# Rescheduling the attention loop: second quad's score matmuls, the turn-back of finished values, and their normalisation

A Trainium2 kernel in raw Bass, reviewed for correctness before it was run.

## The reference

~~~python
import numpy as np
import jax
import jax.numpy as jnp
def _softmax(x, axis=-1):
    return jax.nn.softmax(x, axis=axis)
def _gelu(x):
    return jax.nn.gelu(x, approximate=True)
def _silu(x):
    return jax.nn.silu(x)
def _sigmoid(x):
    return jax.nn.sigmoid(x)
def _layernorm(x, axis=-1, eps=1e-05):
    m = jnp.mean(x, axis=axis, keepdims=True)
    v = jnp.var(x, axis=axis, keepdims=True)
    return (x - m) / jnp.sqrt(v + eps)
def _scatter_add(tgt, idx, src, axis=0):
    return tgt.at[idx].add(src)
def _segment_sum(src, seg, n):
    return jax.ops.segment_sum(src, seg, n)
kernel_name = 'mk_adj_ffn_d1_adj_r2_9a0968'
def setup_inputs(seed: int=0):
    np.random.seed(seed)
    _w = jnp.asarray
    def _rec_inputs():
        import jax
        import jax.numpy as jnp
        _gk = jax.random.key(seed)
        x = -0.001547 + 1.001 * jax.random.normal(jax.random.fold_in(_gk, 1), (512, 128), jnp.float32)
        _w = (1.0 + jnp.arange(512, dtype=jnp.float32)) ** (-0.5)
        _w = _w / _w.mean()
        _pij = jnp.clip(0.03125 * _w[:, None] * _w[None, :], 0.0, 1.0)
        _a = jax.random.uniform(jax.random.fold_in(_gk, 2), (512, 512)) < _pij
        adj = _a.astype(jnp.int32)
        return (x, adj)
    x, adj = _rec_inputs()
    def _L0_gnn_setup():
        import jax, jax.numpy as jnp
        import numpy as np
        BT, BN, D, H = (512, 512, 128, 8)
        DH = D // H
        key = jax.random.key(seed)
        ks = jax.random.split(key, 16)
        s = 1.0 / np.sqrt(D)
        return {'h_target': jax.random.normal(ks[0], (BT, D), jnp.float32), 'h_neigh': jax.random.normal(ks[1], (BN, D), jnp.float32), 'adjacency': jax.random.randint(ks[2], (BT, BN), 0, 2, jnp.int32), 'edge_types': jax.random.randint(ks[3], (BT, BN), 0, 2, jnp.int32), 'Wq': jax.random.normal(ks[4], (D, D), jnp.float32) * s, 'bq': jnp.zeros((D,), jnp.float32), 'Wk': jax.random.normal(ks[5], (D, D), jnp.float32) * s, 'bk': jnp.zeros((D,), jnp.float32), 'Wv': jax.random.normal(ks[6], (D, D), jnp.float32) * s, 'bv': jnp.zeros((D,), jnp.float32), 'Wo': jax.random.normal(ks[7], (D, D), jnp.float32) * s, 'bo': jnp.zeros((D,), jnp.float32), 'E': jax.random.normal(ks[8], (2, D), jnp.float32)}
    _L0_gnn_all = _L0_gnn_setup()
    _L0_gnn_in = {k: v for k, v in _L0_gnn_all.items() if k in ('h_neigh', 'Wq', 'bq', 'Wk', 'bk', 'Wv', 'bv', 'Wo', 'bo', 'E')}
    del _L0_gnn_all
    def _L0_ffn_setup():
        import jax, jax.numpy as jnp
        import numpy as np
        INPUT_WIDTH = 128
        DEPTH = 7
        OUTPUT_WIDTH = 128
        N_NODES = 2 ** (DEPTH + 1) - 1
        key = jax.random.key(seed)
        k_x, k_w1, k_w2 = jax.random.split(key, 3)
        init1 = 1.0 / np.sqrt(INPUT_WIDTH)
        x = jax.random.normal(k_x, (2, 512, INPUT_WIDTH), dtype=jnp.float32)
        w1s = jax.random.uniform(k_w1, (N_NODES, INPUT_WIDTH), jnp.float32, -init1, init1)
        b1s = jnp.zeros((N_NODES,), jnp.float32)
        w2s = jax.random.uniform(k_w2, (N_NODES, INPUT_WIDTH, OUTPUT_WIDTH), jnp.float32, -init1, init1)
        b2s = jnp.zeros((N_NODES, OUTPUT_WIDTH), jnp.float32)
        return {'x': x, 'w1s': w1s, 'b1s': b1s, 'w2s': w2s, 'b2s': b2s}
    _L0_ffn_all = _L0_ffn_setup()
    _L0_ffn_in = {k: v for k, v in _L0_ffn_all.items() if k in ('w1s', 'b1s', 'w2s', 'b2s')}
    del _L0_ffn_all
    return {'x': x, 'adj': adj, 'L0_gnn_h_neigh': _L0_gnn_in['h_neigh'], 'L0_gnn_Wq': _L0_gnn_in['Wq'], 'L0_gnn_bq': _L0_gnn_in['bq'], 'L0_gnn_Wk': _L0_gnn_in['Wk'], 'L0_gnn_bk': _L0_gnn_in['bk'], 'L0_gnn_Wv': _L0_gnn_in['Wv'], 'L0_gnn_bv': _L0_gnn_in['bv'], 'L0_gnn_Wo': _L0_gnn_in['Wo'], 'L0_gnn_bo': _L0_gnn_in['bo'], 'L0_gnn_E': _L0_gnn_in['E'], 'L0_ffn_w1s': _L0_ffn_in['w1s'], 'L0_ffn_b1s': _L0_ffn_in['b1s'], 'L0_ffn_w2s': _L0_ffn_in['w2s'], 'L0_ffn_b2s': _L0_ffn_in['b2s']}
def reference(x, adj, L0_gnn_h_neigh, L0_gnn_Wq, L0_gnn_bq, L0_gnn_Wk, L0_gnn_bk, L0_gnn_Wv, L0_gnn_bv, L0_gnn_Wo, L0_gnn_bo, L0_gnn_E, L0_ffn_w1s, L0_ffn_b1s, L0_ffn_w2s, L0_ffn_b2s):
    import jax
    import jax.numpy as jnp
    def _L0_gnn_ref(h_target, h_neigh, adjacency, edge_types, Wq, bq, Wk, bk, Wv, bv, Wo, bo, E):
        import jax, jax.numpy as jnp
        import numpy as np
        BT, BN, D, H = (512, 512, 128, 8)
        DH = D // H
        Bt, d = h_target.shape
        Bn = h_neigh.shape[0]
        msg = h_neigh[None, :, :] + E[edge_types]
        q = (h_target @ Wq.T + bq).reshape(Bt, H, DH)
        k = (msg @ Wk.T + bk).reshape(Bt, Bn, H, DH)
        v = (msg @ Wv.T + bv).reshape(Bt, Bn, H, DH)
        scores = jnp.einsum('bhd,bnhd->bhn', q, k) / np.sqrt(DH).astype(np.float32)
        mask = adjacency[:, None, :] == 0
        scores = jnp.where(mask, jnp.float32(-1000000000.0), scores)
        attn = jax.nn.softmax(scores, axis=-1)
        attn = jnp.where(mask, jnp.float32(0.0), attn)
        out = jnp.einsum('bhn,bnhd->bhd', attn, v).reshape(Bt, d)
        return out @ Wo.T + bo
    def _L0_ffn_ref(x, w1s, b1s, w2s, b2s):
        import jax, jax.numpy as jnp
        import numpy as np
        INPUT_WIDTH = 128
        DEPTH = 7
        OUTPUT_WIDTH = 128
        N_NODES = 2 ** (DEPTH + 1) - 1
        B, S, D = x.shape
        flat_x = x.reshape(B * S, D)
        T = flat_x.shape[0]
        current = jnp.zeros((T,), dtype=jnp.int32)
        all_nodes = []
        all_logits = []
        for _ in range(DEPTH + 1):
            all_nodes.append(current)
            score = jnp.einsum('td,td->t', flat_x, w1s[current]) + b1s[current]
            all_logits.append(score)
            choice = ((jnp.sign(score) + 1.0) / 2.0).astype(jnp.int32)
            current = current * 2 + choice + 1
        logits = jnp.stack(all_logits, axis=1)
        path_weights = jax.nn.gelu(jnp.abs(logits), approximate=False)
        out = jnp.zeros((T, OUTPUT_WIDTH), dtype=x.dtype)
        for i in range(DEPTH + 1):
            nodes_i = all_nodes[i]
            t_i = jnp.einsum('td,tdo->to', flat_x, w2s[nodes_i]) + b2s[nodes_i]
            out = out + t_i * path_weights[:, i][:, None]
        return out.reshape(B, S, OUTPUT_WIDTH)
    x = x + _L0_gnn_ref(_layernorm(x, axis=-1), L0_gnn_h_neigh, adj, adj, L0_gnn_Wq, L0_gnn_bq, L0_gnn_Wk, L0_gnn_bk, L0_gnn_Wv, L0_gnn_bv, L0_gnn_Wo, L0_gnn_bo, L0_gnn_E)
    x = x + _L0_ffn_ref(_layernorm(x, axis=-1)[None], L0_ffn_w1s, L0_ffn_b1s, L0_ffn_w2s, L0_ffn_b2s)[0]
    return x
_drawn_inputs = setup_inputs
def setup_inputs(seed=0):
    import zlib
    import numpy as np
    out = dict(_drawn_inputs(seed))
    spreads = {'L0_gnn_bq': (0.0, 0.1),
     'L0_gnn_bk': (0.0, 0.1),
     'L0_gnn_bv': (0.0, 0.1),
     'L0_gnn_bo': (0.0, 0.1),
     'L0_ffn_b1s': (0.0, 0.1),
     'L0_ffn_b2s': (0.0, 0.1)}
    factors = {}
    for name, (base, spread) in spreads.items():
        noise = np.random.default_rng([zlib.crc32(name.encode()), seed]).standard_normal(out[name].shape)
        drawn = base * np.exp(spread * noise) if base else spread * noise
        out[name] = jnp.asarray(drawn.astype(out[name].dtype))
    for name, factor in factors.items():
        out[name] = (out[name] * factor).astype(out[name].dtype)
    return out
~~~

## The kernel before

This version passed the check below.

Parts that the change does not touch are left out, as marked.

~~~python
from contextlib import ExitStack
import concourse.bass as bass
from concourse import mybir
F32 = mybir.dt.float32
I32 = mybir.dt.int32
F16 = mybir.dt.float16
BF16 = mybir.dt.bfloat16
AX_X = mybir.AxisListType.X
ALU = mybir.AluOpType
ACT = mybir.ActivationFunctionType
P = 128
N_TOK = 512
N_NEIGH = 512
D = 128
HEADS = 8
DH = D // HEADS
TILES = N_TOK // P
NT = N_NEIGH // P
UNITS = TILES * HEADS
DEPTH = 7
LEVELS = DEPTH + 1
NODES = 2 ** LEVELS - 1
NODES_PAD = 2 ** LEVELS
LEAVES = 2 ** DEPTH
LEAF0 = LEAVES - 1
EPS = 1e-5
MASKED = 1e9
SCALE = float(DH) ** -0.5
RING = 4
W2_PARTS = 4
HALF = 4
STEP = 2 * HALF
DVE_BANKS = (0, 2, 3, 5, 7)
ACT_BANKS = (1, 4, 6)
DVE_SUMS = 3
POOL_SUMS = 2
SUMS = DVE_SUMS + POOL_SUMS
BIAS_BANK = 7
SUMMED_AFTER = ((), (0, 1), (2,), (3,))
STORED_AFTER = ((), (), (0, 1), (2, 3))
LAG = 2
QUAD = 4
SLOTS = 2 * QUAD
V_COLS = 32
TINY = 1e-30
WARM_UP = 12
PARTS = 3
SIDE = 2
BANDS = 4
BAND = P // BANDS
PRODUCTS = ((0, 0), (0, 1), (1, 2))
SPLIT_AT = 3 * (NODES_PAD // W2_PARTS)
Q_SLICES = ((0, P), (P, N_TOK))
TILE_SLICES = tuple((lo // P, hi // P) for lo, hi in Q_SLICES)
GROUPS = ((0, 2), (2, 4))
WQ, WK, WV, WO = 0, SIDE, 2 * SIDE, 2 * SIDE + 1
BQ, BK, EDGE = 0, SIDE, 2 * SIDE
BIASES = 2 * D + NODES
# ... lines 59 to 90 left out
def gnn_ffn_kernel(nc, x, adj, neigh_t, w_t, cols, rows, w1_t, w2_t, b2, x1_rows, out):
    with ExitStack() as ctx:
        def sb(name, shape, dt=F32):
            return ctx.enter_context(nc.sbuf_tensor(name, shape, dt))
        def ps(name):
            return ctx.enter_context(nc.psum_tensor(name, [P, 512], F32))
        def sem(name):
            return ctx.enter_context(nc.semaphore(name))
# ... lines 99 to 131 left out
        early = sb("early", [P, SUMS + 1, TILES * D])
        v_st = sb("v_st", [P, NT, HEADS, V_COLS])
        prob = sb("prob", [P, RING, N_NEIGH])
        prob_t = sb("prob_t", [P, 2, N_NEIGH])
        negmax = sb("negmax", [P, TILES, HEADS])
        psums = sb("psums", [P, TILES, HEADS])
        o_t = sb("o_t", [P, N_TOK])
        x1 = sb("x1", [P, TILES, D])
# ... lines 140 to 183 left out
        s_ps = ctx.enter_context(nc.psum_tensor("s_ps", [P, 4, 512], F32))
# ... lines 185 to 241 left out
        def _(sp):
# ... lines 243 to 251 left out
            for i in range(W2_PARTS):
                n0, n1 = i * per, min((i + 1) * per, NODES)
                if n0 == SPLIT_AT:
                    sp.wait_ge(summed, UNITS // QUAD)
                sp.dma_start(w2[:, n0:n1, :], w2_t[:, n0 * D:n1 * D].rearrange("p (n o) -> p n o", o=D)
                             ).then_inc(w2_in[i], 16)
# ... lines 258 to 330 left out
        def _(act):
# ... lines 332 to 362 left out
            def values_out(t):
                act.wait_ge(summed, 2 * (t + 1))
                nc.scalar.activation(o_t[:, (t % 2) * 2 * P:(t % 2 + 1) * 2 * P], o_ps[t % 2], ACT.Copy
                                     ).then_inc(o_out, 1)
            for u in range(UNITS + LAG):
                v = u - LAG
                if v >= 0 and v % 2 == 0:
                    act.wait_ge(turned, v + 1)
                    if v >= SLOTS:
                        act.wait_ge(summed, (v - SLOTS) // QUAD + 1)
                    nc.scalar.activation(slots[v % SLOTS], turn_ps[0][:], ACT.Copy).then_inc(moved[0], 1)
                if u < UNITS:
                    t, h = divmod(u, HEADS)
                    act.wait_ge(masked, u + 1)
                    nc.scalar.activation(prob[:, u % RING, :], prob[:, u % RING, :], ACT.Exp,
# ... lines 378 to 382 left out
                if u == 3:
                    query(1, 1, misc_ps[:, P:])
                    query_first(1)
                if u >= 13 and (u - 13) % HEADS == 0:
                    values_out((u - 13) // HEADS)
            values_out(TILES - 1)
            for i, (t0, t1) in enumerate(GROUPS):
# ... lines 390 to 399 left out
            act.wait_ge(zero_ready, 1)
            act.wait_ge(summed, UNITS // QUAD)
            for j in range(1, SUMS):
                nc.scalar.activation(acc[:, j], zero_col[:].unsqueeze(2).to_broadcast([P, TILES, D]), ACT.Copy
# ... lines 404 to 425 left out
            def scale(s, e, at):
                for i, j in enumerate(ACT_BANKS):
                    if i and ACT_BANKS[i - 1] < HALF <= j:
                        entries_ahead(nc, nc.scalar, entry, nodes, at)
                    act.wait_ge(multiplied[j], e)
                    act.wait_ge(pooled[i], e)
                    nc.scalar.activation(scaled_sb[:, i, :], product_ps[j], ACT.Copy,
                                         scale=coef[:, s, bass.ds(node_at(nc.scalar, entry, j), 1)]
                                         ).then_inc(scaled[i], STEP)
            def move_biases(s, end):
                if s < len(GROUPS):
                    t0, t1 = GROUPS[s]
                    act.wait_ge(biased, s + 1)
                    nc.scalar.activation(acc[:, SUMS, t0:t1], misc_ps[:, t0 * D:t1 * D].rearrange(
                        "p (t d) -> p t d", d=D), ACT.Copy).then_inc(bias_moved, 1)
            tile_turns(nc.scalar, lengths, entry, nodes, scale, move_biases)
        @block.tensor
        def _(pe):
            def keep_busy(n):
                for _ in range(n):
                    nc.tensor.matmul(s_ps[:, 3, :], ones_h[:], count_row[:], start=True, stop=True)
            def transposes(bank, src, done, t0=0, t1=TILES):
                for t in range(t0, t1):
                    last = nc.tensor.transpose(bank[:, t * P:(t + 1) * P], src[:, t, :], ident[:])
                last.then_inc(done, 1)
            def queries(i, g, bank):
                lo, hi = Q_SLICES[i]
                nc.tensor.matmul(bank, w_sb[:, WQ + g, :], h_t[:, lo:hi], start=True, stop=True
                                 ).then_inc(q_done[i], 1)
            pe.wait_ge(idle_ready, 1)
            for _ in range(WARM_UP):
                nc.tensor.matmul(score_ps[3], idle[:, 0:P], idle, start=True, stop=True)
            pe.wait_ge(consts, 3)
            pe.wait_ge(w_in, 16)
            pe.wait_ge(msg_ready, 1)
            nc.tensor.matmul(score_ps[0], w_sb[:, WK, :], msg[:], start=True, stop=True).then_inc(k_done, 1)
            pe.wait_ge(h_ready, 1)
            transposes(turn_ps[0], h_sb, h_turned, *TILE_SLICES[0])
            nc.tensor.matmul(score_ps[1], w_sb[:, WK + 1, :], msg[:], start=True, stop=True).then_inc(k_done, 1)
            pe.wait_ge(ht_ready, 1)
            for g in range(SIDE):
                queries(0, g, turn_ps[1][:, g * P:(g + 1) * P])
            for m in range(NT):
                last = nc.tensor.matmul(score_ps[2][:, m * D:(m + 1) * D], msg[:, m * P:(m + 1) * P],
                                        w_sb[:, WV, :], start=True, stop=True)
            last.then_inc(v_done, 1)
            pe.wait_ge(h_ready, 2)
            transposes(misc_ps, h_sb, h_turned, *TILE_SLICES[1])
            def scores(first, last):
                units = range(first, last)
                for u in units:
                    if u >= RING:
                        pe.wait_ge(masked, u - RING + 1)
                for u in units:
                    if u in (0, BANDS):
                        pe.wait_ge(k_first[u // BANDS], 2)
                        pe.wait_ge(k_third[u // BANDS], 1)
                        pe.wait_ge(k_moved[u // BANDS], 2)
                    if u == 1:
                        pe.wait_ge(k_moved[1], 2)
                    if u in (0, HEADS):
                        pe.wait_ge(q_first[u // HEADS], 1)
                        pe.wait_ge(q_second[u // HEADS], 1)
                        pe.wait_ge(q_third[u // HEADS], 1)
                    if u == 2:
                        pe.wait_ge(v_ready, 1)
                for i, (k, q) in enumerate(PRODUCTS):
                    for u in units:
                        t, h = divmod(u, HEADS)
                        g, band = divmod(h, BANDS)
                        rows = slice(band * BAND, (band + 1) * BAND)
                        ins = nc.tensor.matmul(score_ps[u % RING], q_st[rows, q, g, t * P:(t + 1) * P],
                                               k_st[rows, k, g, :], start=(i == 0), stop=(i == len(PRODUCTS) - 1))
                        if i == len(PRODUCTS) - 1:
                            ins.then_inc(scored, 1)
            def weighted_values(quad, m):
                t, g = divmod(quad, 2)
                if m == 0:
                    for i in range(2):
                        pe.wait_ge(moved[i], 2 * (quad + 1))
                    if quad == 0:
                        pe.wait_ge(v_ready, 1)
                    if quad == 2:
                        pe.wait_ge(q_moved[1], SIDE)
                    if g == 0 and t >= 2:
                        pe.wait_ge(o_moved, t - 1)
                for j in range(QUAD):
                    h = g * QUAD + j
                    last = nc.tensor.matmul(o_ps[t % 2][j * V_COLS:(j + 1) * V_COLS, g * P:(g + 1) * P],
                                            v_st[:, m, h, :], slots[(quad * QUAD + j) % SLOTS][:, m * P:(m + 1) * P],
                                            start=(m == 0), stop=(m == NT - 1))
                if m == NT - 1:
                    last.then_inc(summed, 1)
            def values_back(t):
                pe.wait_ge(o_out, t + 1)
                for g in range(2):
                    lo = ((t % 2) * 2 + g) * P
                    last = nc.tensor.transpose((aux_ps, misc_ps)[t % 2][:, (2 + g) * P:(3 + g) * P],
                                               o_t[:, lo:lo + P], ident[:])
                last.then_inc(o_back, 1)
            scores(0, 2)
            scores(2, QUAD)
            for u in range(UNITS):
                quad, place = divmod(u, QUAD)
                if quad > 0 and place == 2:
                    weighted_values(quad - 1, 0)
                    weighted_values(quad - 1, 1)
                if place == 2 and u + 2 < UNITS:
                    scores(u + 2, u + 2 + QUAD)
                if quad > 0 and place == 3:
                    weighted_values(quad - 1, 2)
                    weighted_values(quad - 1, 3)
                if u >= 14 and (u - 14) % HEADS == 0:
                    values_back((u - 14) // HEADS)
                pe.wait_ge(exped, u + 1)
                if u >= 2:
                    pe.wait_ge(moved[u % 2], moved_before(u)[u % 2])
                if u == 1:
                    pe.wait_ge(q_moved[0], SIDE)
                for m in range(NT):
                    last = nc.tensor.transpose(turn_ps[u % 2][:, m * P:(m + 1) * P],
                                               prob[:, u % RING, m * P:(m + 1) * P], ident[:])
                last.then_inc(turned, 1)
                if u in (1, 2):
                    if u == 1:
                        pe.wait_ge(ht_ready, 2)
                    else:
                        pe.wait_ge(q_moved[1], 1)
                    queries(1, u - 1, misc_ps[:, P:])
            for m in range(NT):
                weighted_values(UNITS // QUAD - 1, m)
            pe.wait_ge(o_moved, GROUPS[0][1])
            transposes(turn_ps[0], o_sb, o_turned, *GROUPS[0])
            values_back(TILES - 1)
            pe.wait_ge(consts2, 10)
            keep_busy(2)
            pe.wait_ge(o_moved, TILES)
            transposes(turn_ps[1], o_sb, o_turned, *GROUPS[1])
            keep_busy(1)
            for i, (t0, t1) in enumerate(GROUPS):
                pe.wait_ge(ot_ready, i + 1)
                for t in range(t0, t1):
                    last = nc.tensor.matmul((misc_ps, aux_ps)[i][:, t * D:(t + 1) * D], o_t[:, t * P:(t + 1) * P],
                                            w_sb[:, WO, :], start=True, stop=True)
                last.then_inc(projected, 1)
            for i, (t0, t1) in enumerate(GROUPS):
                keep_busy((11, 3)[i])
                pe.wait_ge(h_ready, 3 + i)
                transposes(turn_ps[i], h_sb, h_turned, t0, t1)
            pe.wait_ge(w1_in, 16)
            for i, (t0, t1) in enumerate(GROUPS):
                pe.wait_ge(ht_ready, 3 + i)
                for t in range(t0, t1):
                    last = nc.tensor.matmul(s_ps[:, i, (t - t0) * NODES_PAD:(t - t0) * NODES_PAD + NODES],
                                            h_t[:, t * P:(t + 1) * P], w1_sb[:], start=True, stop=True)
                last.then_inc(node_scored, 1)
            keep_busy(13)
            pe.wait_ge(path_ready, 1)
            for t in range(TILES):
                last = nc.tensor.matmul(aux_ps[:, 0:1], path[:, t, LEAF0:NODES], ones_h[:, 0:1],
                                        start=(t == 0), stop=(t == TILES - 1))
            last.then_inc(leaves_counted, 1)
            keep_busy(1)
            pe.wait_ge(leaf_count_ready, 1)
            for t in range(TILES):
                dst = turn_ps[0][:, t * LEAVES:(t + 1) * LEAVES]
                nc.tensor.matmul(dst, leaf_count[:], before[:], start=True, stop=False)
                for other in range(t):
                    nc.tensor.matmul(dst, ones_h[:], path[:, other, LEAF0:NODES], start=False, stop=False)
                last = nc.tensor.matmul(dst, before[:], path[:, t, LEAF0:NODES], start=False, stop=True)
            last.then_inc(placed, 1)
            def by_order(dst, s, values, stop=True):
                n = len(values(0))
                for t in range(TILES):
                    for i, value in enumerate(values(t)):
                        last = nc.tensor.matmul(dst, perm[:, t, s * P:(s + 1) * P], value,
                                                start=(t == 0 and i == 0), stop=(t == TILES - 1 and i == n - 1))
                return last
            keep_busy(6)
            pe.wait_ge(pos_ready, 1)
            for c in range(2):
                for t in range(TILES):
                    last = nc.tensor.matmul(aux_ps[:, c * (TILES + 1):(c + 1) * (TILES + 1)],
                                            path[:, t, c * P:(c + 1) * P], from_tile[:, t, :],
                                            start=(t == 0), stop=(t == TILES - 1))
            last.then_inc(counted, 1)
            pe.wait_ge(active_ready, 1)
            nc.tensor.matmul(misc_ps[:, 0:TILES], before[:], active_h[:, 0, :], start=True, stop=True)
            nc.tensor.matmul(misc_ps[:, TILES:2 * TILES], ones_h[:], active_h[:, 0, :], start=True, stop=False)
            nc.tensor.matmul(misc_ps[:, TILES:2 * TILES], before[:], active_h[:, 1, :], start=False, stop=True)
            for c in range(2):
                last = nc.tensor.matmul(misc_ps[0:1, 2 * TILES:3 * TILES], ones_h[:, 0:1], active_h[:, c, :],
                                        start=(c == 0), stop=(c == 1))
            last.then_inc(ranked, 1)
            keep_busy(2)
            pe.wait_ge(perm_ready, 1)
            for s in range(TILES):
                last = by_order(turn_ps[0][:, s:s + 1], s, lambda t: [token_col[:, t:t + 1]])
            last.then_inc(tokens_sorted, 1)
            for s in range(TILES):
                last = by_order(s_ps[:, 2 + s // 2, (s % 2) * NODES_PAD:(s % 2 + 1) * NODES_PAD], s,
                                lambda t: [path[:, t, :]])
            last.then_inc(path_sorted, 1)
            pe.wait_ge(chosen_ready, 1)
            for half in range(2):
                for c in range(2):
                    last = nc.tensor.matmul(s_ps[0:1, half, :], node_col[:, c:c + 1],
                                            chosen[:, c, half * 512:(half + 1) * 512],
                                            start=(c == 0), stop=(c == 1))
            last.then_inc(listed, 1)
            pe.wait_ge(picked_split, 2 * PARTS - 1)
            pe.wait_ge(counts_moved, 1)
            for s in range(TILES):
                last = by_order(aux_ps[:, s * PARTS * LEVELS:(s + 1) * PARTS * LEVELS], s,
                                lambda t: [picked_p[:, t].rearrange("p i l -> p (i l)")])
            last.then_inc(weight_sorted, 1)
            pe.wait_ge(h_split, 2)
            for t in range(TILES):
                for i in range(2):
                    last = nc.tensor.matmul(turn_ps[1][:], h_p[:, t, i, :], perm[:, t, :],
                                            start=(t == 0 and i == 0), stop=(t == TILES - 1 and i == 1))
            last.then_inc(h_sorted, 1)
            for i in range(W2_PARTS):
                pe.wait_ge(w2_in[i], 16)
            pe.wait_ge(b2_in, 32)
            pe.wait_ge(lists_ready, 2)
            lengths = list_lengths(nc, pe.engine, entries)
            pe.wait_ge(tokens_moved, 1)
            pe.wait_ge(hs_ready, 1)
            pe.wait_ge(coef_ready, 1)
# ... lines 656 to 658 left out
            def products(s, e, at):
                found = list_entries(nc, pe.engine, nodes, at)
                for j in range(STEP):
                    pe.wait_ge(emptied(j), e)
                    if s == 0 and j == HALF:
                        pe.wait_ge(coef_t_ready, 2)
                    if j == BIAS_BANK and 1 <= s <= len(GROUPS):
                        pe.wait_ge(bias_moved, s)
                    nc.tensor.matmul(product_ps[j], hs_t[:, s * P:(s + 1) * P],
# ... lines 668 to 680 left out
        def _(dve):
# ... lines 682 to 710 left out
                return nc.vector.scalar_tensor_tensor(out=out, in0=part, scalar=side[:, 0:1], in1=whole,
                                                      op0=ALU.mult, op1=ALU.add)
            nc.vector.memset(idle, 0.0).then_inc(idle_ready, 1)
            dve.wait_ge(lane_ready, 1)
            then(nc.vector.tensor_scalar(odd[:], lane[:], BAND // 2, None, ALU.bitwise_and))
            nc.vector.tensor_scalar(from_odd[:], odd[:], 0.0, -1.0, ALU.is_gt, ALU.mult).then_inc(sides_ready, 1)
            nc.vector.tensor_scalar(from_even[:], odd[:], 0.0, -1.0, ALU.is_equal, ALU.mult).then_inc(sides_ready, 1)
            for i in range(len(DVE_BANKS)):
                dve.sem_inc(added[i], STEP)
            dve.wait_ge(col_in, 16)
            nc.vector.tensor_scalar(bq_scaled[:], col_sb[:, BQ:BQ + SIDE], -SCALE, None, ALU.mult).then_inc(bq_ready, 1)
            dve.wait_ge(x_in, 16)
            for t0, t1 in TILE_SLICES:
                statistics(x_sb, t0, t1)
            dve.wait_ge(neigh_in, 16)
            nc.vector.tensor_scalar(msg[:], msg[:], col_sb[:, EDGE:EDGE + 1], None, ALU.add).then_inc(msg_ready, 1)
            def turn_back(i, bank):
                lo, hi = Q_SLICES[i]
                dve.wait_ge(h_turned, i + 1)
                nc.vector.tensor_copy(h_t[:, lo:hi], bank).then_inc(ht_ready, 1)
            def keys_first(g):
                dve.wait_ge(k_moved[g], 2)
                mixed(k_st[:, 0, g, :], k_0[:, g, :], from_odd, k_f[:, g, :]).then_inc(k_first[g], 1)
                mixed(k_r[:, g, :], k_0[:, g, :], from_even, k_f[:, g, :]).then_inc(k_first[g], 1)
            def keys_third(g):
                dve.wait_ge(k_second[g], 1)
                dve.wait_ge(k_first[g], 2)
                mixed(k_st[:, 1, g, :], k_1[:, g, :], from_even, k_r[:, g, :]).then_inc(k_third[g], 1)
            def query_mixed(i):
                lo, hi = Q_SLICES[i]
                dve.wait_ge(q_first[i], 1)
                mixed(q_r[:, :, lo:hi], q_st[:, 0, :, lo:hi], from_odd, q_f[:, :, lo:hi]).then_inc(q_mixed[i], 1)
            def query_third(i):
                lo, hi = Q_SLICES[i]
                dve.wait_ge(q_second[i], 1)
                dve.wait_ge(q_mixed[i], 1)
                mixed(q_st[:, 2, :, lo:hi], q_st[:, 1, :, lo:hi], from_odd, q_r[:, :, lo:hi]).then_inc(q_third[i], 1)
            def masks(i):
                t0, t1 = TILE_SLICES[i]
                nc.vector.tensor_scalar(mask[:, t0:t1], adj_sb[:, t0:t1], 0.0, MASKED, ALU.is_equal, ALU.mult
                                        ).then_inc(mask_ready, 1)
            for i, (t0, t1) in enumerate(TILE_SLICES):
                normalise(x_sb, 1 + i, t0, t1)
            dve.wait_ge(sides_ready, 2)
            turn_back(0, turn_ps[0][:, 0:P])
            keys_first(0)
            dve.wait_ge(q_first[0], 1)
            nc.vector.tensor_tensor(q_st[:, 1, :, 0:P], q_f[:, :, 0:P], q_st[:, 0, :, 0:P], ALU.subtract
                                    ).then_inc(q_second[0], 1)
            query_mixed(0)
            query_third(0)
            keys_third(0)
            dve.wait_ge(adj_in, 16)
            masks(0)
            dve.wait_ge(v_done, 1)
            dve.wait_ge(row_in, 16)
            dve.wait_ge(v_room, 2)
            nc.vector.tensor_tensor(v_st[:, :, :, 0:DH], score_ps[2].rearrange("p (m h c) -> p m h c", h=HEADS, c=DH),
                                    row_sb[:, BV:BV + D].rearrange("p (h c) -> p h c", c=DH).unsqueeze(1
                                    ).to_broadcast([P, NT, HEADS, DH]), ALU.add).then_inc(v_ready, 1)
            def normalise_values(t):
                dve.wait_ge(o_back, t + 1)
                nc.vector.tensor_scalar(psums[:, t, :], back_ps[t % 2][:, :, DH], TINY, None, ALU.max
                                        ).then_inc(o_scaled, 1)
                dve.wait_ge(o_scaled, 2 * t + 1)
                nc.vector.reciprocal(psums[:, t, :], psums[:, t, :]).then_inc(o_scaled, 1)
                dve.wait_ge(o_scaled, 2 * t + 2)
                nc.vector.tensor_tensor(o_sb[:, t, :].rearrange("p (h c) -> p h c", c=DH), back_ps[t % 2][:, :, 0:DH],
                                        psums[:, t, :].unsqueeze(2).to_broadcast([P, HEADS, DH]), ALU.mult
                                        ).then_inc(o_moved, 1)
            for u in range(UNITS + LAG):
                if u in (0, HEADS):
                    dve.wait_ge(mask_ready, 1 + u // HEADS)
                if u == 1:
                    keys_first(1)
                if u == 2:
                    turn_back(1, misc_ps[:, P:])
                if u == 3:
                    keys_third(1)
                if u == 4:
                    masks(1)
                if u == 5:
                    query_mixed(1)
                if u == 7:
                    query_third(1)
                if u < UNITS:
                    t, h = divmod(u, HEADS)
                    dve.wait_ge(scored, u + 1)
                    if u >= RING:
                        dve.wait_ge(turned, u - RING + 1)
                    nc.vector.tensor_tensor_reduce(out=prob[:, u % RING, :], in0=score_ps[u % RING],
                                                   in1=mask[:, t, :], scale=1.0, scalar=0.5 * MASKED,
                                                   op0=ALU.add, op1=ALU.min,
                                                   accum_out=negmax[:, t, h:h + 1]).then_inc(masked, 1)
                v = u - LAG
                if v >= 0 and v % 2 == 1:
                    dve.wait_ge(turned, v + 1)
                    if v >= SLOTS:
                        dve.wait_ge(summed, (v - SLOTS) // QUAD + 1)
                    nc.vector.tensor_copy(slots[v % SLOTS], turn_ps[1][:]).then_inc(moved[1], 1)
                if u >= 15 and (u - 15) % HEADS == 0:
                    normalise_values((u - 15) // HEADS)
            normalise_values(TILES - 1)
            dve.wait_ge(x_biased, 1)
            for i, (t0, t1) in enumerate(GROUPS):
                dve.wait_ge(projected, i + 1)
                nc.vector.tensor_tensor(x1[:, t0:t1], x_sb[:, t0:t1], (misc_ps, aux_ps)[i][:, t0 * D:t1 * D
                                        ].rearrange("p (t d) -> p t d", d=D), ALU.add).then_inc(x1_ready, 1)
                dve.wait_ge(x1_ready, i + 1)
                statistics(x1, t0, t1)
            for i, (t0, t1) in enumerate(GROUPS):
                normalise(x1, 3 + i, t0, t1)
            dve.wait_ge(h_ready, 4)
            nc.vector.tensor_copy(h_p[:, :, 0, :], h_sb[:]).then_inc(h_split, 1)
            dve.wait_ge(h_split, 1)
            nc.vector.tensor_tensor(h_p[:, :, 1, :], h_sb[:], h_p[:, :, 0, :], ALU.subtract).then_inc(h_split, 1)
            node_scores = s_ps[:, 0:2, :].rearrange("p b (t n) -> p (b t) n", n=NODES_PAD)
            b1 = row_sb[:, B1:].unsqueeze(1)
            dve.wait_ge(consts2, 10)
            for i, (t0, t1) in enumerate(GROUPS):
                dve.wait_ge(node_scored, i + 1)
                then(nc.vector.tensor_tensor(scores_b[:, t0:t1, 0:LEAF0], node_scores[:, t0:t1, 0:LEAF0],
                                             b1[:, :, 0:LEAF0].to_broadcast([P, t1 - t0, LEAF0]), ALU.add))
                nc.vector.tensor_scalar(sides[:, t0:t1, 0:LEAF0, 0], scores_b[:, t0:t1, 0:LEAF0], 0.0, None,
                                        ALU.is_le)
                ins = nc.vector.tensor_scalar(sides[:, t0:t1, 0:LEAF0, 1], scores_b[:, t0:t1, 0:LEAF0], 0.0, None,
                                              ALU.is_gt)
            then(ins)
            for l in range(DEPTH):
                n, at = 2 ** l, 2 ** l - 1
                child = path[:, :, 2 * at + 1:2 * at + 1 + 2 * n].rearrange("p t (n c) -> p t n c", c=2)
                ins = nc.vector.tensor_tensor(child, sides[:, :, at:at + n, :], path[:, :, at:at + n].unsqueeze(3
                                              ).to_broadcast([P, TILES, n, 2]), ALU.mult)
                if l < DEPTH - 1:
                    then(ins)
            ins.then_inc(path_ready, 1)
            dve.wait_ge(leaves_counted, 1)
            nc.vector.tensor_copy(leaf_count[:], aux_ps[:, 0:1].to_broadcast([P, P])).then_inc(leaf_count_ready, 1)
            then(nc.vector.tensor_tensor(scores_b[:, :, LEAF0:NODES], node_scores[:, :, LEAF0:NODES],
                                         b1[:, :, LEAF0:NODES].to_broadcast([P, TILES, LEAVES]), ALU.add))
            dve.wait_ge(path_ready, 1)
            then(nc.vector.tensor_tensor(prod[:, :, 0:NODES], scores_b[:, :, 0:NODES], path[:, :, 0:NODES],
                                         ALU.mult))
            dve.wait_ge(placed, 1)
            then(nc.vector.tensor_tensor(place_l, turn_ps[0][:].rearrange("p (t n) -> p t n", n=LEAVES),
                                         path[:, :, LEAF0:NODES], ALU.mult))
            then(nc.vector.tensor_reduce(pos[:], place_l, AX_X, ALU.add))
            nc.vector.tensor_tensor(from_tile[:], pos[:].unsqueeze(2).to_broadcast([P, TILES, TILES + 1]),
                                    tile_row[:].unsqueeze(1).to_broadcast([P, TILES, TILES + 1]), ALU.is_ge
                                    ).then_inc(pos_ready, 1)
            for t in range(TILES):
                ins = nc.vector.tensor_scalar(perm[:, t, :], count_row[:], pos[:, t:t + 1], None, ALU.is_equal)
            ins.then_inc(perm_ready, 1)
            dve.wait_ge(counted, 1)
            counts = aux_ps[:, 0:2 * (TILES + 1)].rearrange("p (c t) -> p c t", c=2)
            nc.vector.tensor_copy(counts_sb[:], counts).then_inc(counts_moved, 1)
            dve.wait_ge(counts_moved, 1)
            nc.vector.tensor_tensor(active_h[:], counts_sb[:, :, 0:TILES], counts_sb[:, :, 1:], ALU.is_gt
                                    ).then_inc(active_ready, 1)
            then(nc.vector.tensor_tensor(active[:].rearrange("p (c t) -> p c t", c=2), counts_sb[:, :, 0:TILES],
                                         counts_sb[:, :, 1:], ALU.is_gt))
            for l in range(LEVELS):
                ins = nc.vector.tensor_reduce(picked[:, :, l], prod[:, :, 2 ** l - 1:2 ** (l + 1) - 1], AX_X, ALU.add)
            ins.then_inc(picked_ready, 1)
            dve.wait_ge(tokens_sorted, 1)
            nc.vector.tensor_copy(token_s[:], turn_ps[0][:, 0:TILES]).then_inc(tokens_moved, 1)
            dve.wait_ge(ranked, 1)
            then(nc.vector.tensor_copy(rank[:], misc_ps[:, 0:2 * TILES]))
            for c in range(2):
                for s in range(TILES):
                    i = c * TILES + s
                    ins = nc.vector.tensor_scalar(chosen[:, c, s * NODES_PAD:(s + 1) * NODES_PAD],
                                                  count_row[:, 0:NODES_PAD], rank[:, i:i + 1],
                                                  active[:, i:i + 1], ALU.is_equal, ALU.mult)
            ins.then_inc(chosen_ready, 1)
            length = misc_ps[0:1, 2 * TILES:3 * TILES]
            then(nc.vector.tensor_scalar(turned_up[:], length, STEP - 1.0, None, ALU.add))
            nc.vector.tensor_scalar(entries[:], turned_up[:], -STEP, None, ALU.bitwise_and).then_inc(lists_ready, 1)
            dve.wait_ge(weighted, 2)
            split(picked[:], [picked_p[:, :, i, :] for i in range(PARTS)], picked_split)
            dve.wait_ge(weight_sorted, 1)
            parts = aux_ps[:, 0:TILES * PARTS * LEVELS].rearrange("p (s i l) -> p s l i", i=PARTS, l=LEVELS)
            then(nc.vector.tensor_reduce(weight_s[:], parts, AX_X, ALU.add))
            dve.wait_ge(path_s_ready, 1)
            for l in range(LEVELS):
                n = 2 ** l
                nc.vector.tensor_tensor(coef[:, :, n - 1:2 * n - 1], path_s[:, :, n - 1:2 * n - 1],
                                        weight_s[:, :, l:l + 1].to_broadcast([P, TILES, n]), ALU.mult)
            nc.vector.memset(coef[:, :, NODES:NODES_PAD], 0.0).then_inc(coef_ready, 1)
            dve.wait_ge(x1_sorted, 16 * TILES)
            dve.wait_ge(acc_zero, SUMS - 1)
            dve.wait_ge(lists_ready, 2)
            lengths = list_lengths(nc, dve.engine, entries)
            entry = entry_registers(nc.vector, "entry_dve")
            def add_up(s, e, at):
                for i, j in enumerate(DVE_BANKS):
                    if i and DVE_BANKS[i - 1] < HALF <= j:
                        entries_ahead(nc, nc.vector, entry, nodes, at)
                    dve.wait_ge(multiplied[j], e)
                    if i + DVE_SUMS < len(DVE_BANKS):
                        dve.wait_ge(added[i + DVE_SUMS], e)
                    if i >= DVE_SUMS:
# ... lines 913 to 929 left out
_INS = ("x", "adj", "neigh_t", "w_t", "cols", "rows", "w1_t", "w2_t", "b2")
def kernel(**inputs):
# ... lines 932 to 934 left out
    g = {k: np.asarray(v) for k, v in inputs.items()}
    twice = np.repeat(np.arange(HEADS).reshape(HEADS, 1, 1) * DH + np.arange(DH), 2, axis=1).reshape(-1)
    wq, wk = g["L0_gnn_Wq"][twice], g["L0_gnn_Wk"][twice]
    bq, bk = (g[name][twice].reshape(SIDE, P) for name in ("L0_gnn_bq", "L0_gnn_bk"))
# ... lines 939 to 951 left out
    for name in _INS:
        a = np.ascontiguousarray(laid[name])
        arrays[f"in_{name}"] = a
        args.append(nc.dram_tensor(f"in_{name}", a.shape, mybir.dt.from_np(a.dtype), kind="ExternalInput").ap())
    args.append(nc.dram_tensor("x1_rows", (N_TOK, D), F32, kind="Internal").ap())
    args.append(nc.dram_tensor("out_x", (N_TOK, D), F32, kind="ExternalOutput").ap())
# ... lines 958 to 961 left out
~~~

## The change

The change smooths the software pipeline of the attention phase. The scores of the second quad of units are split into two pairs, issued after the transposes of unit 2 and before those of unit 4, so that early probability transposes do not queue behind a full batch waiting on keys. The turn-back of each finished target tile moves one unit later on the tensor engine, and the vector engine's normalisation moves three units later. Neither engine should then stall on a copy or transpose that is still in flight.

~~~diff
--- before.py
+++ after.py
@@ -529,15 +529,17 @@
                 quad, place = divmod(u, QUAD)
                 if quad > 0 and place == 2:
                     weighted_values(quad - 1, 0)
                     weighted_values(quad - 1, 1)
-                if place == 2 and u + 2 < UNITS:
+                if place == 2 and QUAD < u + 2 < UNITS:
                     scores(u + 2, u + 2 + QUAD)
+                if u == QUAD:
+                    scores(u + 2, u + QUAD)
                 if quad > 0 and place == 3:
                     weighted_values(quad - 1, 2)
                     weighted_values(quad - 1, 3)
-                if u >= 14 and (u - 14) % HEADS == 0:
-                    values_back((u - 14) // HEADS)
+                if u >= 15 and (u - 15) % HEADS == 0:
+                    values_back((u - 15) // HEADS)
                 pe.wait_ge(exped, u + 1)
                 if u >= 2:
                     pe.wait_ge(moved[u % 2], moved_before(u)[u % 2])
                 if u == 1:
@@ -551,8 +553,10 @@
                         pe.wait_ge(ht_ready, 2)
                     else:
                         pe.wait_ge(q_moved[1], 1)
                     queries(1, u - 1, misc_ps[:, P:])
+                if u == 2:
+                    scores(QUAD, QUAD + 2)
             for m in range(NT):
                 weighted_values(UNITS // QUAD - 1, m)
             pe.wait_ge(o_moved, GROUPS[0][1])
             transposes(turn_ps[0], o_sb, o_turned, *GROUPS[0])
@@ -807,10 +811,10 @@
                     dve.wait_ge(turned, v + 1)
                     if v >= SLOTS:
                         dve.wait_ge(summed, (v - SLOTS) // QUAD + 1)
                     nc.vector.tensor_copy(slots[v % SLOTS], turn_ps[1][:]).then_inc(moved[1], 1)
-                if u >= 15 and (u - 15) % HEADS == 0:
-                    normalise_values((u - 15) // HEADS)
+                if u >= 18 and (u - 18) % HEADS == 0:
+                    normalise_values((u - 18) // HEADS)
             normalise_values(TILES - 1)
             dve.wait_ge(x_biased, 1)
             for i, (t0, t1) in enumerate(GROUPS):
                 dve.wait_ge(projected, i + 1)
~~~

## The check

The check is the build for the chip, then a run in the instruction-level simulator with its race detector on. The run must end, and the outputs must be finite and agree with the reference within bounds. The ways it can end:

A. it passes
B. a data race: two accesses to the same memory (SBUF, PSUM or DRAM) that nothing orders, a PSUM bank conflict among them
C. a semaphore race: a wait that different increments can meet, or an increment or clear that is not ordered with a wait and can change what the wait sees
D. deadlock or hang: instructions wait on each other for ever, whether the build finds the cycle, the simulator stops, or the run times out
E. NaN or inf turns up in an output or on the way
F. wrong values: finite, but they differ from the reference by more than the check allows
G. a read of memory that was never written or still holds another tile's data, or an access out of bounds
H. the build refuses the kernel: no space, an operand or instruction that the hardware rules do not allow, or a check of the builder such as low-precision accumulation
I. the chip stops the program with an error

## The review, before the run

**Split scores, coverage.** Before, `scores(4, 8)` ran at u = 2. Now `QUAD < u + 2` is 4 < 4 at u = 2, so it is skipped. `scores(QUAD, QUAD + 2)` gives units 4 and 5 after the transposes of unit 2, and `scores(u + 2, u + QUAD)` at u = 4 gives units 6 and 7. From u = 6 the old form resumes with `scores(8, 12)`. Every unit is scored once and in order, so `scored` still counts to 32.

**Split scores, waits.**
- Units 4 and 5 wait for `masked` 1 and 2, and units 6 and 7 for 3 and 4, so each score bank is read before it is rewritten.
- The wait on `k_third[1]` is fed by `keys_third(1)`, which the vector engine runs at u = 3 before its wait on `scored` 4. Unit 3 was scored up front.
- Before the new place, PE needs `exped` 3, `moved[0]` 1 and `q_moved[1]` 1. None of these depends on `scored` 5.
- The vector engine's unit 4 needs `scored` 5, given after u = 2. Its unit 6 needs `scored` 7, given at PE's u = 4.
- `scores(8, 12)` needs `masked` 8, which needs `scored` 8 and `turned` 4. Both are already issued. No cycle here.

**PSUM accumulation.** Each unit keeps its own bank and its own start/stop group over three products. Splitting the batch does not mix groups.

**Turn-back on PE.** `values_back` now runs at u = 15, 23 and 31 for t = 0, 1, 2, then once after the loop for t = 3. `values_out` on the scalar engine runs at u = 13, 21 and 29, then once after the loop, so `o_out` arrives. `values_out(2)` reuses the half of `o_t` that `values_back(0)` read. It waits for `summed` 6, which PE issues at u = 27, after u = 15. The aux bank is rewritten at u = 22, after PE's wait for `o_moved` 1 there, and again by `values_back(2)` at u = 31. The misc bank is rewritten after the wait for `o_moved` 2.

**Normalisation on the vector engine.** This place deserves the least trust. The loop is `for u in range(UNITS + LAG)`, which is range(34), so u ends at 33. The old condition fired at u = 15, 23 and 31, for t = 0, 1, 2. The new one, `if u >= 18 and (u - 18) % HEADS == 0`, fires at 18 and 26. The third firing would be at u = 34, which the loop does not reach. `normalise_values(2)` is therefore never issued, and the call after the loop is only `normalise_values(TILES - 1)`, t = 3.

The semaphores in that call count absolutely. Tiles 0 and 1 leave `o_scaled` at 4. Tile 3's `tensor_scalar` raises it to 5. Then `dve.wait_ge(o_scaled, 2 * t + 1)` asks for 7. Only this function increments `o_scaled` in the visible code, and the vector engine is itself blocked, so the value stays at 5.

PE passes `pe.wait_ge(o_moved, GROUPS[0][1])` with 2, transposes the first group, runs `values_back(3)`, and stops at `pe.wait_ge(o_moved, TILES)`, which asks for 4 while `o_moved` stands at 2. Everything downstream waits behind these two engines.

**Could something else fail first?**
- The waits for `o_moved` 1 at u = 22 and 2 at u = 30 are met by the normalisations at u = 18 and 26. Their `o_back` 1 and 2 come from PE's u = 15 and 23.
- The unwritten `o_sb[:, 2]` is not read, because PE stops before transposing the second group.
- `keep_busy(2)` writes score bank 3 only after `exped` 32, which implies that the vector engine has read it.
- No new race or uninitialised read comes before the stop. Shapes, dtypes and numerics are unchanged.

Chances: A 2%, B 2%, C 1%, D 92%, E 0.5%, F 1%, G 1%, H 0.3%, I 0.2%.

Forecast: D.

## The result

The version deadlocked.

~~~text
DeadlockException: Deadlock detected!
simulate(): machine quiescent with 45 timeline(s) still parked — deadlock:
  core 0 I-101: parked on SemWait { wait: SyncWait { sync_type: semaphore, id: 117, ant_name: Some("veps_ready"), wait_mode: sem_ge_imm, wait_value: Some(3), wait_reg: None }, receive_overhead_ns: 35 }
  core 0 I-103: parked on DeviceAcquire { device: Engine { engine: Pool, component: WAIT_STAGE }, role: OTHER, parts: DeviceParts { mask: 65535, mode: 0 } }
  core 0 I-104: parked on DeviceAcquire { device: Engine { engine: Pool, component: WAIT_STAGE }, role: OTHER, parts: DeviceParts { mask: 65535, mode: 0 } }
  core 0 I-1245: parked on DeviceAcquire { device: Engine { engine: PE, component: WAIT_STAGE }, role: OTHER, parts: DeviceParts { mask: 65535, mode: 0 } }
  core 0 I-1245: parked on SemWait { wait: SyncWait { sync_type: semaphore, id: 161, ant_name: Some("o_moved"), wait_mode: sem_ge_imm, wait_value: Some(4), wait_reg: None }, receive_overhead_ns: 29 }
  core 0 I-1246: parked on DeviceAcquire { device: Engine { engine: PE, component: WAIT_STAGE }, role: OTHER, parts: DeviceParts { mask: 65535, mode: 0 } }
  core 0 I-1247: parked on DeviceAcquire { device: Engine { engine: PE, component: WAIT_STAGE }, role: OTHER, parts: DeviceParts { mask: 65535, mode: 0 } }
  core 0 I-1249: parked on DeviceAcquire { device: Engine { engine: PE, component: WAIT_STAGE }, role: OTHER, parts: DeviceParts { mask: 65535, mode: 0 } }
  core 0 I-1250: parked on DeviceAcquire { device: Engine { engine: PE, component: WAIT_STAGE }, role: OTHER, parts: DeviceParts { mask: 65535, mode: 0 } }
  core 0 I-1252: parked on DeviceAcquire { device: Engine { engine: PE, component: WAIT_STAGE }, role: OTHER, parts: DeviceParts { mask: 65535, mode: 0 } }
  core 0 I-1253: parked on DeviceAcquire { device: Engine { engine: PE, component: WAIT_STAGE }, role: OTHER, parts: DeviceParts { mask: 65535, mode: 0 } }
  core 0 I-1254: parked on DeviceAcquire { device: Engine { engine: PE, component: WAIT_STAGE }, role: OTHER, parts: DeviceParts { mask: 65535, mode: 0 } }
  core 0 I-1260: parked on DeviceAcquire { device: Engine { engine: PE, component: ISSUE_QUEUE }, role: OTHER, parts: DeviceParts { mask: 65535
~~~

## The repair

A later version passed the same check. Against the failing version:

~~~diff
--- before.py
+++ after.py
@@ -806,20 +806,20 @@
                                                    in1=mask[:, t, :], scale=1.0, scalar=0.5 * MASKED,
                                                    op0=ALU.add, op1=ALU.min,
                                                    accum_out=negmax[:, t, h:h + 1]).then_inc(masked, 1)
                 v = u - LAG
                 if v >= 0 and v % 2 == 1:
                     dve.wait_ge(turned, v + 1)
                     if v >= SLOTS:
                         dve.wait_ge(summed, (v - SLOTS) // QUAD + 1)
                     nc.vector.tensor_copy(slots[v % SLOTS], turn_ps[1][:]).then_inc(moved[1], 1)
-                if u >= 18 and (u - 18) % HEADS == 0:
-                    normalise_values((u - 18) // HEADS)
+                if u >= 17 and (u - 17) % HEADS == 0:
+                    normalise_values((u - 17) // HEADS)
             normalise_values(TILES - 1)
             dve.wait_ge(x_biased, 1)
             for i, (t0, t1) in enumerate(GROUPS):
                 dve.wait_ge(projected, i + 1)
                 nc.vector.tensor_tensor(x1[:, t0:t1], x_sb[:, t0:t1], (misc_ps, aux_ps)[i][:, t0 * D:t1 * D
                                         ].rearrange("p (t d) -> p t d", d=D), ALU.add).then_inc(x1_ready, 1)
                 dve.wait_ge(x1_ready, i + 1)
                 statistics(x1, t0, t1)
             for i, (t0, t1) in enumerate(GROUPS):
~~~

## Why

**Cause.** The fault is the moved condition on the vector engine:

`if u >= 18 and (u - 18) % HEADS == 0:`
`normalise_values((u - 18) // HEADS)`

It sits in `for u in range(UNITS + LAG)`. With `UNITS` 32 and `LAG` 2, u runs from 0 to 33. The old condition fired at u = 15, 23 and 31, for tiles 0, 1 and 2. The new one fires at 18 and 26. Its third firing would be at u = 34, which is outside the loop.

The call after the loop is `normalise_values(TILES - 1)`, which is tile 3 only. Tile 2 is therefore never normalised, and two increments of `o_scaled` and one of `o_moved` do not exist in the program.

**Order of events.** On the tensor engine, `values_back` runs at u = 15, 23 and 31 and once after the loop, so `o_back` reaches 4. On the vector engine, tiles 0 and 1 leave `o_scaled` at 4 and `o_moved` at 2. The call for tile 3 passes its wait on `o_back` 4, and its `tensor_scalar` raises `o_scaled` to 5. It then reaches `dve.wait_ge(o_scaled, 2 * t + 1)`, which asks for 7. In the printed code only this function increments `o_scaled`, and the engine is stopped inside it.

On the tensor engine, after the loop, `pe.wait_ge(o_moved, GROUPS[0][1])` asks for 2 and passes. The first group of transposes, `values_back(TILES - 1)` and `keep_busy(2)` follow. Then comes `pe.wait_ge(o_moved, TILES)`, which asks for 4. The report shows exactly this wait: I-1245 parked on `o_moved` with `wait_value: Some(4)`. In the printed code, no other tensor-engine wait on `o_moved` asks for 4; those in `weighted_values` ask for 1 and 2.

This is not a circle between two engines. The vector engine waits for increments that were never issued, and the tensor engine waits behind it. Even without the `o_scaled` waits, `o_moved` would stop at 3.

**The repair.** It changes only the number 18 to 17 in the condition and in the index. The firings become 17, 25 and 33, and 33 is the last trip, so tiles 0, 1 and 2 run in the loop and tile 3 after it. `o_scaled` reaches 8 and `o_moved` reaches 4. At u = 33 the vector engine has already waited for `turned` 32. On the tensor engine that increment comes after `values_back(2)` in the same trip u = 31, so `o_back` 3 is on its way. The missing work is restored, so this is a cure and not a loosened wait.

**What is cleared.** The repair leaves the split of the second quad's scores and the move of `values_back` from 14 to 15 untouched, and that version passed. Neither belongs to the fault.

**Not settled.** The report is cut off before any line that names the vector engine, so its stop at `o_scaled` 7 is read from the code. The wait of I-101 on `veps_ready` 3, whose line names no engine, fits a `statistics` call on `x1` that is never reached, but the body of `statistics` is among the lines left out.

## On a chip

The fault would hang on a chip too, because the missing increments are absent from the instruction stream whatever the timing. This rests on the code and on the Trainium skill page "Debugging Trainium Hangs", which lists unsatisfiable semaphore waits as a cause of kernel hangs; it was not run on a chip.

## The review in hindsight

The review was right, in letter and in place. The deciding step was to write out the loop's range, "range(34), so u ends at 33", and list the firings of the new condition: 18, 26, and 34 "which the loop does not reach". It then checked what the call after the loop covers and found only t = 3.

It carried the absolute counts of `o_scaled` through to 5 against 7, and placed the tensor engine at `pe.wait_ge(o_moved, TILES)`, the wait that the tool later printed. It also closed the score split with numbers, and the passing repair leaves that split as it was. There is no real flaw to name.

## What to carry to other kernels

When a step of a software pipeline is moved to a later trip, list every trip on which the new condition fires and compare the last one with the end of the loop. Then check that the calls after the loop cover exactly the tiles that are left. Here a shift to 17 puts the last firing on the last trip and passes, while 18 drops one tile. Where waits use absolute counts, one dropped call can leave later waits on the same semaphores short, so add up the increments for the whole run against the largest wait.
